# A change to a kernel

A Trainium2 kernel in raw Bass. Each change is traced through the code before it is run; then its result is given, and at the end why.

## The inputs

The reference program's inputs, by name, type and shape:

~~~text
x: float32 [6250, 128]
src: int32 [206250]
dst: int32 [206250]
edge_attr_48: float32 [206250, 48]
L0_gnn_w_self: float32 [128, 128]
L0_gnn_w_neigh: float32 [128, 128]
L0_gnn_b_neigh: float32 [128]
L1_gnn_Wl: float32 [128, 128]
L1_gnn_bl: float32 [128]
L1_gnn_Wr: float32 [128, 128]
L1_gnn_gn_weight: float32 [128]
L1_gnn_gn_bias: float32 [128]
L1_gnn_mean_scale: float32 [128]
L2_gnn_W: float32 [3, 128, 128]
L2_gnn_att_src: float32 [3, 4, 32]
L2_gnn_att_dst: float32 [3, 4, 32]
L2_gnn_bias: float32 [3, 128]
L3_gnn_u: float32 [64, 16]
L3_gnn_W1: float32 [288, 256]
L3_gnn_b1: float32 [256]
L3_gnn_W2: float32 [256, 128]
L3_gnn_b2: float32 [128]
~~~

## The kernel

This version passes the check below. Parts that the changes do not touch are left out, as marked.

~~~python
from collections import namedtuple
from contextlib import ExitStack
import concourse.bass as bass
from concourse import mybir
P = 128
D = 128
HEADS = 4
HC = D // HEADS
HW = HC + 1
AW = HEADS * HW
ROW = AW + HEADS
TW = ROW + HEADS
LAYERS = 3
# ... lines 14 to 18 left out
TG = 7
# ... lines 20 to 22 left out
PARTS = 3
# ... lines 24 to 28 left out
SUB = 2
SUB_SHIFT = 1
UNIT = 16 // SUB
RING = 4 * UNIT
CELL_GROUP = 128 // SUB
PAIR = 2
# ... lines 35 to 47 left out
BOUNDED = "tile indices are clamped to the last tile when the table is made"
Geometry = namedtuple("Geometry", "nodes edges tiles chunks slots blocks rows groups cell_blocks")
def geometry(nodes, edges):
    tiles = -(-nodes // (P * TG)) * TG
    chunks = -(-edges // P)
    slots = -(-(chunks + tiles - 1) // (2 * GROUP)) * 2 * GROUP
    blocks = slots // P if slots % P == 0 else slots // P + 1
    cell_blocks = -(-(chunks + tiles * P // SUB - 1) // P)
    return Geometry(nodes=nodes, edges=edges, tiles=tiles, chunks=chunks, slots=slots,
                    blocks=blocks, rows=blocks * P, groups=slots // GROUP, cell_blocks=cell_blocks)
def build_graph_network(nc, g, a, out):
    NT, NS, NB, NR, NG = g.tiles, g.slots, g.blocks, g.rows, g.groups
    NTG = NT // TG
    KB = g.cell_blocks
    CELL_SLOTS = KB * P // CELL_GROUP
    CG = -(-(g.chunks + NT * P // SUB - 1) // CELL_GROUP)
# ... lines 64 to 66 left out
    FREE = 1
# ... lines 68 to 72 left out
    cell_rows = nc.dram_tensor("cell_rows", [CG, P, BW], BF16).ap()
# ... lines 74 to 80 left out
    with ExitStack() as ctx:
# ... lines 82 to 88 left out
        bank = ctx.enter_context(nc.psum_tensor("bank", [P, 8, 512], F32))
# ... lines 90 to 106 left out
        dst_parts = sb("dst_parts", [P, NT * PARTS * HEADS], BF16)
# ... lines 108 to 134 left out
        bias_row = sb("bias_row", [PARTS, D])
        bias_parts = sb("bias_parts", [PARTS, D], BF16)
        part_ones = sb("part_ones", [PARTS, P], BF16)
        node_bias = sb("node_bias", [P, 2, D])
        att_bias = sb("att_bias", [PARTS, LAYERS, D])
        w_tab = sb("w_tab", [D, LAYERS, TW])
        tab_bias = sb("tab_bias", [PARTS, LAYERS, TW], BF16)
# ... lines 142 to 157 left out
        att_part = scratch_mem[0:PARTS, 0:PARTS * LAYERS * D // 2].bitcast(BF16).rearrange(
            "p (m n d) -> p m n d", m=PARTS, n=LAYERS)
        att_own = over(2 * GW, PARTS, LAYERS, D)
        bias_own = over(2 * GW + LAYERS * D, PARTS, D)
        bias_part = scratch_mem[0:PARTS, PARTS * LAYERS * D // 2:PARTS * (LAYERS + 1) * D // 2].bitcast(BF16).rearrange(
            "p (m d) -> p m d", m=PARTS)
        turned_own, turned_mean = (tr_a, tr_d), (tr_b, tr_e)
# ... lines 165 to 222 left out
        CELL_HOMES, first = [], 0
        for home in (acc, dst_local, src_of):
            n = min(KB - first, (NT * ROW if home is acc else NR) // (2 * P))
            if n:
                CELL_HOMES.append((first, n, home[:, 0:2 * P * n].rearrange("p (k c) -> p k c", k=n)))
            first += n
        assert first == KB
        def cell_row(k):
            for first, n, rows in CELL_HOMES:
                if first <= k < first + n:
                    return rows[:, k - first, :]
# ... lines 234 to 241 left out
        folded = carve(D + 2)
# ... lines 243 to 277 left out
        parts_t = dst_parts[:, :].rearrange("p (t m h) -> p t m h", m=PARTS, h=HEADS)
# ... lines 279 to 281 left out
        def cols(b, t):
            return bank[:, b + t // 4, (t % 4) * P:(t % 4 + 1) * P]
        def by_tile(v):
            return v.rearrange("p (t d) -> p t d", t=TG)
        def table_cols(i, t):
            b = 2 + 3 * (i % 2)
            return bank[:, b + t // 3, t % 3 * TW:(t % 3 + 1) * TW]
        def table_banks(i):
            b = 2 + 3 * (i % 2)
            return (((0, 6), bank[:, b:b + 2, 0:3 * TW].rearrange("p b (t w) -> p b t w", w=TW)),
                    ((6, TG), bank[:, b + 2:b + 3, 0:TW].rearrange("p b (t w) -> p b t w", w=TW)))
# ... lines 293 to 301 left out
        d0 = sems("d0", "begun made cells kept moved0 moved1 moved2 moved3 summed folded joined added keyed")
        d1 = sems("d1", "summed folded joined added")
# ... lines 304 to 311 left out
        n2 = sems("n2", "scaled turned copied product gelu joined gathered_sums colsum centred squares "
                        "summed colvar colroot norm_ready x_done bias_split")
        n3 = sems("n3", "scored weights weighed summed joined elu next turned copied hidden relu "
                        "product added stats_gathered stored")
        st = sems("stats", "x_kept loaded0 loaded1 placed scanned turned copied stored0 stored1 carried "
                           "carry_spread bound_loaded joined x_back")
        att = sems("att", "staged picked rows_loaded turned dst_scored summed added flags0 flags1 "
# ... lines 319 to 322 left out
        CB = CG // BUFS
        LEFT = CG % BUFS
        UNITS = CELL_GROUP // UNIT
        BLOCKS_AT_ONCE = BUFS // PER_BLOCK
        assert CG <= CELL_SLOTS and KB % (BUFS // PER_BLOCK) == 0 and NT % (UNITS - 1) == 0
# ... lines 328 to 332 left out
        BACK_AT, SCALE_AT, ENDS_AT, CROSS_AT = 0, P, GROUP * PARTS * HEADS, GROUP * PARTS * HEADS + 2 * GROUP
# ... lines 334 to 349 left out
        def cell_groups(eng, rounds, step):
            with eng.Fori(0, rounds) as it:
# ... lines 352 to 355 left out
        def over_groups(eng, steps):
# ... lines 357 to 360 left out
            ahead = max(by for _, by in steps)
            for i in range(-ahead, 0):
                run(i)
            if NTG > ahead:
                with eng.Fori(0, NTG - ahead) as i:
                    run(i)
            for i in range(max(NTG - ahead, 0), NTG):
                run(i)
        @block.sync
        def _(sp):
# ... lines 371 to 388 left out
            for dst, src in ((w_self[:, :], a["w_self"]), (w_neigh[:, :], a["w_neigh"]),
# ... lines 390 to 396 left out
                             (bias_row[:, :], a["b_l"].unsqueeze(0).to_broadcast([PARTS, D])),
                             (node_bias[:, 0, :], a["b_neigh"].unsqueeze(0).to_broadcast([P, D])),
                             (node_bias[:, 1, :], a["b2"].unsqueeze(0).to_broadcast([P, D])),
                             (u0[:, :], a["u"][0, :].unsqueeze(1)),
                             (b1[:, :], a["b1"].rearrange("(m k) -> k m", k=P)),
                             (norm_par[:, 0, :], a["gn_weight"].unsqueeze(0).to_broadcast([P, D])),
                             (norm_par[:, 1, :], a["gn_bias"].unsqueeze(0).to_broadcast([P, D])),
                             (norm_par[:, 2, :], a["mean_scale"].unsqueeze(0).to_broadcast([P, D]))):
                sp.dma_start(dst, src).then_inc(pre.weights_loaded, 16)
                weights += 1
            for n in range(LAYERS):
                sp.dma_start(att_bias[:, n, :], a["att_bias"][n, :].unsqueeze(0).to_broadcast([PARTS, D])
# ... lines 409 to 434 left out
            def scan_loads(n, group, q):
# ... lines 436 to 438 left out
                for half in range(2):
                    sp.dma_start(ea_flag[half * EA:(half + 1) * EA, q, :, :],
                                 segment_flags[:, bass.ds(half * EH + r * SCAN, SCAN)].unsqueeze(0)
                                 .to_broadcast([EA, 2, SCAN])).then_inc(st_loaded[q], 16)
            sp.dma_start(bound[:, :], a["dst_line"][EH:EH + 2].unsqueeze(0).to_broadcast([P, 2])
                         ).then_inc(st.bound_loaded, 16)
            sp.wait_ge(d0.joined, CG + 3)
# ... lines 446 to 449 left out
            sp.wait_ge(d1.folded, 2)
            sp.dma_start(cell_mem[BUFS - 1], cells_of(BUFS - 1)).then_inc(cells_moved[BUFS - 1], 16)
            def load_cells(it, f):
                sp.wait_ge(d1.summed, it * BUFS + f + 1)
# ... lines 454 to 463 left out
            with sp.Fori(0, NTG) as i:
# ... lines 465 to 469 left out
            def load_dst(slot):
                sp.dma_start(pick_t, dst_rows[bass.ds(slot, GROUP), :].unsqueeze(0).to_broadcast([P, GROUP, P])
                             ).then_inc(att.rows_loaded, 16)
            def load_flags(slot, b):
                for view, col in ((start_flag, 0), (end_flag, 1)):
                    sp.dma_start(view[:, b, :].rearrange("s (h e) -> s h e", h=HEADS),
                                 change_rows[bass.ds(slot, GROUP), col:col + P].unsqueeze(1)
                                 .to_broadcast([GROUP, HEADS, P])).then_inc(att_flags[b], 16)
                sp.dma_start(masks[:, b, :, :],
                             slot_masks[:, bass.ds(slot + 1, GROUP + 1)].unsqueeze(0)
                             .to_broadcast([HEADS, 3, GROUP + 1])).then_inc(att_flags[b], 16)
# ... lines 481 to 484 left out
            for n in range(LAYERS):
# ... lines 486 to 506 left out
                if n < LAYERS - 1:
                    with sp.Fori(0, NTG) as i:
# ... lines 509 to 515 left out
            with sp.Fori(0, NTG) as i:
                sp.wait_ge(n3.added, i + 1 + FREE)
# ... lines 518 to 521 left out
        def _(pool):
# ... lines 523 to 528 left out
            pool.wait_ge(pre.indexed, 1)
            for k in range(KB):
                pool.indirect_dma_start(cell_row(k), None, edge_cells,
                                        bass.IndirectOffsetOnAxis(chunk_idx[:, k:k + 1], 0)
                                        ).then_inc(pre.cells_gathered, 16)
            pool.wait_ge(pre.edge_flags, 1)
            for k in range(NB):
                pool.indirect_dma_start(sd_row[:, k, :], None, a["chunks"],
                                        bass.IndirectOffsetOnAxis(chunk_idx[:, KB + k:KB + k + 1], 0)
                                        ).then_inc(pre.rows_gathered, 16)
            def scale_sums(s, i):
                pool.wait_ge(s.turned, 2 * i + FREE)
                pool.sem_inc(tick, 1)
                pool.tensor_tensor(sq[:, :, :], acc_t[:, bass.ds(i * TG, TG), 0:D],
                                   inv_degree[:, bass.ds(i * TG, TG)].unsqueeze(2).to_broadcast([P, TG, D]),
                                   ALU.mult).then_inc(s.scaled, 1)
            def node_stats(i):
                for t in range(i * TG, (i + 1) * TG):
                    pool.indirect_dma_start(node_stats_in[:, t, :], None, edge_stats,
                                            bass.IndirectOffsetOnAxis(last_row[:, t:t + 1], 0)
                                            ).then_inc(n3.stats_gathered, 16)
            pool.wait_ge(n1.inverted, 1)
            pool.wait_ge(pre.x_again, 16)
            pool.sem_inc(n1.turned, FREE)
            with pool.Fori(0, NTG) as i:
                scale_sums(n1, i)
                x_group = X[:, bass.ds(i * TG, TG), :]
                pool.tensor_tensor(x_group, x_group, node_bias[:, 0, :].unsqueeze(1).to_broadcast([P, TG, D]),
                                   ALU.add).then_inc(n1.joined, 1)
            pool.wait_ge(n1.turned, 2 * NTG + FREE)
            pool.drain()
            pool.memset(acc[:, :], 0.0).then_inc(n1.cleared, 1)
            pool.wait_ge(d1.added, CG + 2)
            pool.sem_inc(n2.turned, FREE)
            with pool.Fori(0, NTG) as i:
                scale_sums(n2, i)
                x_group = X[:, bass.ds(i * TG, TG), :]
                for m in range(PARTS):
                    pool.tensor_tensor(x_group, x_group, Hp[:, bass.ds(i * TG, TG), m * D:(m + 1) * D], ALU.add)
                    pool.drain()
                pool.tensor_tensor(x_group, x_group, norm_par[:, 1, :].unsqueeze(1).to_broadcast([P, TG, D]),
                                   ALU.add).then_inc(n2.joined, 1)
            pool.wait_ge(n2.norm_ready, 1)
            with pool.Fori(0, NTG) as i:
                x_group = X[:, bass.ds(i * TG, TG), :]
                out_group = acc_t[:, bass.ds(i * TG, TG), 0:D]
                pool.tensor_tensor(out_group, out_group, tr_b[:, 0, :].unsqueeze(1).to_broadcast([P, TG, D]),
                                   ALU.mult)
                pool.drain()
                pool.tensor_tensor(x_group, x_group, out_group, ALU.add).then_inc(n2.x_done, 1)
            for n in range(LAYERS):
                pool.wait_ge(table_stored, (n + 1) * 16 * NTG)
                if n == 0:
                    pool.sem_inc(att.summed, 2 * NBATCH)
                for it in range(PAIRS):
                    for b in range(2):
                        pool.wait_ge(att.staged, n * (NG + 1) + it * 2 + b + 1)
                        for m in range(NBATCH):
                            pool.wait_ge(att.summed, (n * NG + it * 2 + b) * NBATCH + m + 1)
                            pool.sem_inc(tick, 1)
                            last = LAST_REAL if it * 2 + b == NG - 1 else GROUP
                            for k in range(m * BATCH, min((m + 1) * BATCH, last)):
                                at = b * GROUP + k
                                pool.indirect_dma_start(gathered[:, at, :], None, table,
                                                        bass.IndirectOffsetOnAxis(staged_idx[:, at:at + 1], 0)
                                                        ).then_inc(att_gathered[n][b], 16)
                if n == STATS_LAYERS - 1:
                    for stored in st_stored:
                        pool.wait_ge(stored, 32 * (SCANS // 2 + FREE))
                    pool.wait_ge(st.carried, 1)
                    for i in range(NTG):
                        node_stats(i)
        @block.scalar
        def _(act):
# ... lines 603 to 605 left out
            def normalise(i, base, out, rows=x_flat):
                act.wait_ge(ln.coef, base + i + 1)
                act.sem_inc(act_tick, 1)
                for t in range(TG):
                    done = nc.scalar.activation(out(t), rows[:, bass.ds(i * (TG * D) + t * D, D)], ACT.Relu,
                                                scale=ln_coef[:, 0, t:t + 1], bias=ln_coef[:, 1, t:t + 1])
# ... lines 612 to 620 left out
            def keep_turned(s, i):
# ... lines 622 to 624 left out
                nc.scalar.copy(turned_own[i % 2][:, :, :], by_tile(flat(0))).then_inc(s.copied, 1)
                act.wait_ge(s.turned, 2 * i + 2 + FREE)
                nc.scalar.copy(turned_mean[i % 2][:, :, :], by_tile(flat(2))).then_inc(s.copied, 1)
            def table_out(k, i):
                act.wait_ge(tab.product, k * NTG + i + 1)
                act.sem_inc(act_tick, 1)
                for (first, last), sums in table_banks(i):
                    done = nc.scalar.copy(by_bank(H[:, i * TG + first:i * TG + last, :], last - first),
                                          sums[:, :, :, 0:ROW])
                    done = nc.scalar.copy(by_bank(score_t[:, i * TG + first:i * TG + last, :], last - first),
                                          sums[:, :, :, ROW:TW])
                done.then_inc(tab.rows, 1)
            def table_turned(k, i):
                turned = turned_own[i % 2][:, :, :]
# ... lines 639 to 643 left out
                else:
                    nc.scalar.activation(turned, by_tile(flat(0)), ACT.Identity,
                                         bias=minus_one[:, 0:1]).then_inc(tab.copied, 1)
            def table_stage(k, first):
                each_group(((first, 2), (lambda i: table_turned(k, i), 1), (lambda i: table_out(k, i), 0)))
            with act.Fori(0, NTG) as i:
                root(i, 0)
                normalise(i, 0, to_xn)
            for batch in range(-(-2 * KB // 16)):
                first, last = 16 * batch, min(16 * (batch + 1), 2 * KB)
                act.wait_ge(pre.turned_c, batch + 1)
                nc.scalar.copy(key_lo[:, first * P:last * P], (rows_a, rows_b)[batch % 2][:, 0:(last - first) * P]
# ... lines 656 to 698 left out
            with act.Fori(0, NTG) as i:
                gelu(i)
            act.sem_inc(n2.summed, FREE)
            with act.Fori(0, NTG) as i:
# ... lines 703 to 715 left out
            def act_picks(where, slot):
                for k in range(ROUND):
                    nc.scalar.activation(pick_dist[:, k, :], col_index[:, :], ACT.Abs, scale=-1.0,
                                         bias=dst_local[:, bass.ds(slot + k, 1)])
                act.drain()
                nc.scalar.activation(pick[:, where:where + ROUND, :], pick_dist[:, :, :], ACT.Relu, scale=-1.0,
                                     bias=ones[:, 0:1]).then_inc(att.picked, 1)
                act.drain()
            def build_pick_t(rows, part_no):
# ... lines 725 to 728 left out
                nc.scalar.activation(pick_t[:, ks, :], pick_t[:, ks, :], ACT.Abs, bias=minus_part[:, 0:1])
                act.drain()
                nc.scalar.activation(pick_t[:, ks, :], pick_t[:, ks, :], ACT.Relu, scale=-1.0,
                                     bias=ones[:, 0:1]).then_inc(att.turned, 1)
            for n in range(LAYERS):
# ... lines 734 to 751 left out
                def act_group(it, b, head, ahead):
                    g = it * 2 + b
                    if ahead:
                        stage(1 - b, it + b, it * (2 * GROUP) + (b + 1) * GROUP)
                    for q in range(RNG):
# ... lines 757 to 762 left out
                        if ahead and q == 3:
# ... lines 764 to 767 left out
                        if head and not ahead and q == 3:
                            act_exps(n * NG + g + 1, 1 - b)
                        if ahead and q < 2:
# ... lines 771 to 810 left out
            def mlp_relu(i):
                for m in range(2):
                    act.wait_ge(n3.hidden, i * 2 + m + 1)
                    b = 6 * (1 - m)
                    nc.scalar.activation(hid[:, m, :].rearrange("p (c n) -> p c n", c=2),
                                         bank[:, b:b + 2, 0:TG * P // 2], ACT.Relu,
                                         bias=b1[:, m:m + 1]).then_inc(n3.relu, 1)
# ... lines 818 to 820 left out
        def _(pe):
# ... lines 822 to 849 left out
            for batch in range(batches):
                first, last = 16 * batch, min(16 * (batch + 1), 2 * KB)
                if batch >= 2:
                    pe.wait_ge(pre.copied_c, batch - 1)
                for x in range(first, last):
                    mm = pe.transpose((rows_a, rows_b)[batch % 2][:, (x - first) * P:(x - first + 1) * P],
# ... lines 856 to 874 left out
            def combine(width):
                for t in range(2):
                    mm = pe.matmul(bank[:, 6, t * 256:t * 256 + width], place[:, t * P:(t + 1) * P],
                                   folded[:, 0:width], start=True, stop=True)
# ... lines 879 to 884 left out
            pe.sem_inc(d0.folded, 1)
            def make_cells(it, f):
                for u in range(UNITS):
# ... lines 888 to 896 left out
                    if u == 1:
                        pe.wait_ge(d0.folded, it * BUFS + f + 1)
# ... lines 899 to 902 left out
                    if u == 5:
                        pe.wait_ge(d0.folded, it * BUFS + f + 2)
                        pe.wait_ge(d0.added, it * BUFS + f + 2)
# ... lines 906 to 909 left out
            pe.wait_ge(d0.kept, CG * UNITS + 2)
            pe.wait_ge(d0.folded, CG + 1)
            second_stage((CG - 1) % BUFS, (CG - 1) % 2, range(NT), 3 * D + 1).then_inc(d0.summed, 1)
            for k in range(2):
                pe.wait_ge(d0.folded, CG + 2 + k)
                pe.wait_ge(d0.added, CG + 2 + k)
                combine(D + 1).then_inc(d0.joined, 1)
            pe.wait_ge(n1.degrees, 1)
            pe.matmul(bank[:, 7, 0:NT], tri[:, :], degree, start=True, stop=True)
            pe.matmul(bank[:, 7, 64:64 + NT], ones[:, :], degree, start=True, stop=True).then_inc(n1.prefixed, 1)
            pe.wait_ge(pre.shifts_made, 1)
            for m in range(2):
                pe.matmul(ends_before[:, m, 0:1], one_down, end_cols[:, m, 0:1], start=True, stop=True)
                pe.matmul(ends_before[:, m, 1:NB], one_down, end_cols[:, m, 1:NB], start=True, stop=False)
                pe.matmul(ends_before[:, m, 1:NB], one_over, end_cols[:, m, 0:NB - 1], start=False, stop=True
                          ).then_inc(n1.prefixed, 1)
            def turn_two(s, i):
                if i:
                    pe.wait_ge(s.copied, 2 * i)
                for t in range(TG):
                    for m in range(PARTS):
                        mm = pe.matmul(cols(0, t), Hp[:, bass.ds(i * TG + t, 1), m * D:(m + 1) * D]
                                       .rearrange("p o d -> p (o d)"), ident_bf[:, :],
                                       start=m == 0, stop=m == PARTS - 1)
                mm.then_inc(s.turned, 1)
                pe.wait_ge(s.scaled, i + 1)
                for t in range(TG):
                    mm = pe.transpose(cols(2, t), sq[:, t, :], ident[:, :])
                mm.then_inc(s.turned, 1)
            def two_products(s, i, taken, w_own, w_mean, bias):
                own, mean = turned_own[i % 2], turned_mean[i % 2]
                pe.wait_ge(s.copied, 2 * i + 2)
                pe.wait_ge(taken, i + FREE)
                for t in range(TG):
                    if bias is not None:
                        pe.matmul(cols(4, t), part_ones[:, :], bias, start=True, stop=False)
                    pe.matmul(cols(4, t), own[:, t, :], w_own, start=bias is None, stop=False)
                    mm = pe.matmul(cols(4, t), mean[:, t, :], w_mean, start=False, stop=True)
                mm.then_inc(s.product, 1)
            pe.sem_inc(n1.taken, FREE)
            each_group(((lambda i: turn_two(n1, i), 1),
                        (lambda i: two_products(n1, i, n1.taken, w_self[:, :], w_neigh[:, :], None), 0)))
            pe.wait_ge(d1.folded, 2)
            def sum_cells(it, f):
                pe.wait_ge(cells_moved[f], it * 16 + 16 * (stored_cells(f) + FREE + 1))
                pe.wait_ge(d1.folded, it * BUFS + f + 1)
                second_stage(f, f % 2, range(NT // 2), 3 * D)
                pe.wait_ge(d1.folded, it * BUFS + f + 2)
                pe.wait_ge(d1.added, it * BUFS + f + 1)
                combine(D).then_inc(d1.joined, 1)
                second_stage(f, f % 2, range(NT // 2, NT), 3 * D).then_inc(d1.summed, 1)
            cell_groups(pe, CB, sum_cells)
            for f in range(LEFT):
                sum_cells(CB, f)
            pe.wait_ge(d1.folded, CG + 2)
            pe.wait_ge(d1.added, CG + 1)
            combine(D).then_inc(d1.joined, 1)
            pe.wait_ge(pre.masks_ready, 1)
            pe.transpose(bank[0:3 * MASK_ROWS, 7, 2 * P:3 * P], mask_cols[:, :, :].rearrange("p m k -> p (m k)"),
                         ident[:, :]).then_inc(pre.masks_turned, 1)
            pe.wait_ge(d1.added, CG + 2)
            pe.sem_inc(n2.gelu, FREE)
            pe.wait_ge(n2.bias_split, 1)
            each_group(((lambda i: turn_two(n2, i), 1),
                        (lambda i: two_products(n2, i, n2.gelu, w_r[:, :], w_l[:, :], bias_parts[:, :]), 0)))
            for k, sums in enumerate((xc, xn)):
                pe.wait_ge(n2.gathered_sums, k + 1)
                for t in range(TG):
                    mm = pe.matmul(bank[:, 6 + k, 0:D], ones[:, :], sums[:, t, :], start=t == 0, stop=t == TG - 1)
                mm.then_inc(n2.colsum, 1)
            def table_turn(ready, base, k, i):
                pe.wait_ge(ready, base + i + 1)
                if not (isinstance(i, int) and i == 0):
                    pe.wait_ge(tab.copied, k * NTG + i)
                    pe.sem_inc(pe_tick, 1)
                for t in range(TG):
                    mm = pe.transpose(cols(0, t), xn[:, t, :], ident[:, :])
                mm.then_inc(tab.turned, 1)
            def table_product(k, i, n):
                pe.wait_ge(tab.copied, k * NTG + i + 1)
                if i >= 2:
                    pe.wait_ge(tab.rows, k * NTG + i - 1 + FREE)
                for t in range(TG):
                    pe.matmul(table_cols(i, t), part_ones[:, :], tab_bias[:, n, :], start=True, stop=False)
                    mm = pe.matmul(table_cols(i, t), turned_own[i % 2][:, t, :], w_tab[:, n, :], start=False, stop=True)
                mm.then_inc(tab.product, 1)
            def table_rows(ready, base, k, n):
                each_group(((lambda i: table_turn(ready, base, k, i), 1), (lambda i: table_product(k, i, n), 0)))
            pe.sem_inc(tab.rows, FREE)
            pe.sem_inc(tab.parts, FREE)
            table_rows(ln.normed, 2 * NTG + FREE, 0, 0)
            for n in range(LAYERS):
                def score_quarter(j, slot):
                    _, at = nc.values_load_multi_w_load_instructions(
                        offsets[32:33, bass.ds(slot + 4 * j, 4)], engines=[PE_E], min_val=0,
                        max_val=(NT - 1) * PARTS * HEADS, skip_runtime_bounds_check_because=BOUNDED)
                    for k in range(4 * j, 4 * j + 4):
                        mm = pe.matmul(bank[:, 2, k * PARTS * HEADS:(k + 1) * PARTS * HEADS], pick_t[:, k, :],
                                       dst_parts[:, bass.ds(at[k % 4], PARTS * HEADS)], start=True, stop=True)
                    if j == QG - 1:
                        mm.then_inc(att.dst_scored, 1)
                def scan_turn(n, group, q, m):
                    r = n * (NG * 2) + group * 2 + q
                    if m == 0:
                        pe.wait_ge(st.scanned, r + 1 + FREE)
                    pe.wait_ge(st.copied, r * 2 + m + 2 * FREE)
                    pe.sem_inc(pe_tick, 1)
                    for c in range(SCAN_CHUNKS):
                        mm = pe.transpose(bank[:, 0, c * 2 * EA:(c + 1) * 2 * EA],
                                          (ea_max, ea_sum)[m][:, c * P:(c + 1) * P], ident[0:2 * EA, 0:2 * EA])
                    mm.then_inc(st.turned, 1)
                if n == 0:
                    pe.sem_inc(att.added, FREE_REGIONS)
                    pe.sem_inc(st.turned, 2 * FREE)
                    pe.sem_inc(st.copied, 2 * FREE)
                if n == STATS_LAYERS:
# ... lines 1026 to 1045 left out
                    pe.transpose(bank[0:GROUP, 2, CROSS_AT + HEADS:CROSS_AT + 2 * HEADS], cross[:, 1, :],
                                 ident[0:HEADS, 0:HEADS]).then_inc(att.cross_rows, 1)
                def turn_maxima(head):
                    pe.wait_ge(att.maxima, head + 1)
                    pe.sem_inc(pe_tick, 1)
                    for h in range(HEADS):
                        mm = pe.transpose(bank[:, 3, BACK_AT + h * GROUP:BACK_AT + (h + 1) * GROUP],
                                          seg_m[:, h * P:(h + 1) * P], ident[0:GROUP, 0:GROUP])
                    mm.then_inc(att.max_back, 1)
                def spread_scale(head):
                    pe.wait_ge(att.picked, head * RNG + 1)
                    pe.wait_ge(att.used, head + 1)
                    pe.matmul(bank[:, 3, SCALE_AT:SCALE_AT + HEADS], pick[0:1, 0, :], log_scale[:, :],
                              start=True, stop=True).then_inc(att.scale_rows, 1)
                def score_some(first, last, slot, turned):
                    for j in range(first, last):
                        if j % (QG // 2) == 0:
                            pe.wait_ge(att.turned, turned + j // (QG // 2) + 1)
                        score_quarter(j, slot)
                def sum_batch(G, b, m):
                    if m % (ROUND // BATCH) == 0:
                        pe.wait_ge(att.picked, G * RNG + m // (ROUND // BATCH) + 1)
                    pe.wait_ge(att.weighted, G * NBATCH + m + 1)
                    pe.wait_ge(att.added, G * STEPS + m + FREE + (1 if m >= 2 else 0))
                    for k in range(m * BATCH, (m + 1) * BATCH):
                        mm = pe.matmul(region(k)[:, 0:ROW], pick[:, k, :], gathered[:, b * GROUP + k, :],
                                       start=True, stop=True)
                    mm.then_inc(att.summed, 1)
                def pe_group(it, b, head, ahead):
                    g = it * 2 + b
                    G = n * NG + g
                    slot = it * (2 * GROUP) + (b + 2) * GROUP
                    late = 0 if ahead else 3
                    for m in range(NBATCH):
                        sum_batch(G, b, m)
                        if head and m == 2 + late:
                            turn_scores(G + 1)
                        if head and m == 3 + late:
                            turn_ends(G + 1)
                        if head and m == 4 + late:
                            turn_crossings(G + 1)
                        if head and m == min(5 + late, NBATCH - 1):
                            turn_maxima(G + 1)
                        if n < STATS_LAYERS and m in (4, 5):
                            scan_turn(n, g, 0, m - 4)
                        if ahead and m == 5:
                            score_some(0, 2, slot, (G + 2) * 2)
                        if ahead and m == 6:
                            score_some(2, 5, slot, (G + 2) * 2)
                    if head:
                        spread_scale(G + 1)
                    if n < STATS_LAYERS:
                        scan_turn(n, g, 1, 0)
                    if ahead:
                        score_some(5, QG, slot, (G + 2) * 2)
                    if n < STATS_LAYERS:
                        scan_turn(n, g, 1, 1)
                pe.wait_ge(tab.parts, (n + 1) * NTG + FREE)
                score_some(0, QG, 0, n * NG * 2)
                turn_scores(n * NG)
                turn_ends(n * NG)
                turn_crossings(n * NG)
                turn_maxima(n * NG)
                score_some(0, QG, GROUP, (n * NG + 1) * 2)
                spread_scale(n * NG)
# ... lines 1111 to 1117 left out
            pe.sem_inc(n3.added, FREE)
            with pe.Fori(0, NTG) as i:
                pe.wait_ge(n3.next, i + 1)
                pe.sem_inc(pe_tick, 1)
                for t in range(TG):
                    mm = pe.transpose(cols(4, t)[0:EA, :], cat[:, t, 2 * EA:3 * EA], ident[:, :])
                mm.then_inc(n3.turned, 1)
                pe.wait_ge(n3.added, i + FREE)
                pe.sem_inc(pe_tick, 1)
                for t in range(TG):
                    mm = pe.transpose(cols(2, t)[0:2 * EA, :], cat[:, t, 0:2 * EA], ident[:, :])
                mm.then_inc(n3.turned, 1)
                pe.wait_ge(ln.normed, 3 * NTG + i + 1 + FREE)
                for t in range(TG):
                    mm = pe.transpose(cols(0, t), xn[:, t, :], ident[:, :])
# ... lines 1133 to 1144 left out
                for t in range(TG):
                    for m in range(2):
                        mm = pe.matmul(cols(2, t), hid[:, m, t * P:(t + 1) * P], w2[:, m, :],
# ... lines 1148 to 1150 left out
        def _(dve):
# ... lines 1152 to 1182 left out
            dve.tensor_tensor(merge_at, merge_at, slot_no[:, 0:NB].unsqueeze(1).to_broadcast([P, 2, NB]), ALU.add)
# ... lines 1184 to 1191 left out
            for t, (first, width) in enumerate(((0, KB), (KB, NB))):
                dve.tensor_tensor(hot_hi[:, :, first:first + width],
                                  col_index[:, 0:width].unsqueeze(1).to_broadcast([P, NB, width]),
                                  merge_hi[:, t, :].unsqueeze(2).to_broadcast([P, NB, width]), ALU.is_equal)
            then()
            for t in range(2):
                done = dve.tensor_tensor(hot_lo[:, t * NB:(t + 1) * NB, :],
                                         col_index[:, :].unsqueeze(1).to_broadcast([P, NB, P]),
                                         merge_lo[:, t, :].unsqueeze(2).to_broadcast([P, NB, P]), ALU.is_equal)
# ... lines 1201 to 1217 left out
            for first, last in ((0, KB), (KB, SLOTS)):
                dve.tensor_tensor_scan(upto[:, first:last], ones[:, first:last], total[:, first:last], -1.0,
# ... lines 1220 to 1287 left out
            with dve.Fori(0, NTG - 1) as i:
# ... lines 1289 to 1292 left out
            for first, n, rows in CELL_HOMES:
                done = dve.tensor_tensor(rows[:, :, 0:P], rows[:, :, 0:P],
                                         tmp[:, first:first + n].unsqueeze(2).to_broadcast([P, n, P]), ALU.subtract)
# ... lines 1296 to 1300 left out
            dve.memset(w_tab[:, :, 0:AW], 0.0)
            dve.tensor_copy(w_tab[:, :, AW:TW], bank[:, 4:4 + LAYERS, 0:2 * HEADS])
# ... lines 1303 to 1319 left out
            dve.tensor_tensor(dst_row[:, :, 0:P], dst_row[:, :, 0:P],
                              tmp[:, KB:SLOTS].unsqueeze(2).to_broadcast([P, NB, P]), ALU.subtract)
# ... lines 1322 to 1335 left out
            dve.tensor_scalar(offsets[32:33, 0:NR], rows_b[32:33, 0:NR], float(PARTS * HEADS), None, ALU.mult
# ... lines 1337 to 1344 left out
            dve.memset(folded[:, :], 0.0).then_inc(d0.begun, 1)
            then()
            def put_sum(group, joined, added, width):
# ... lines 1348 to 1351 left out
                dve.wait_ge(added[0], added[1])
                rows = acc[:, bass.ds(at[0], 2 * ROW)].rearrange("p (t w) -> p t w", t=2)[:, :, 0:width]
                dve.tensor_tensor(rows, rows, bank[:, 6, :].rearrange("p (t w) -> p t w", t=2)[:, :, 0:width], ALU.add
                                  ).then_inc(added[0], 1)
            def fold(group, b, summed, width):
                dve.tensor_scalar(place[:, :], col256[:, :], rel_node[:, bass.ds(group, 1)], None, ALU.is_equal)
                dve.wait_ge(summed[0], summed[1])
                done = dve.tensor_reduce(folded[:, 0:D], bank[:, 4 + b, 0:3 * D].rearrange("p (m f) -> p f m", m=PARTS),
                                         AX.X, ALU.add)
                if width > D:
                    done = dve.tensor_copy(folded[:, D:width], bank[:, 4 + b, 3 * D:2 * D + width])
# ... lines 1363 to 1365 left out
            dve.sem_inc(d0.added, 1)
            def hot_cells(it, f):
# ... lines 1368 to 1373 left out
                for u in range(UNITS):
                    dve.wait_ge(d0.cells, it * (BUFS * UNITS) + f * UNITS + u + 1)
                    for x, hot, width in ((1, hot_src, P), (0, hot_cell, CELLS)):
                        shape, first = [P, UNIT // PAIR, width, PAIR], u * UNIT % RING // PAIR
                        made = dve.tensor_tensor(
                            hot[:, first:first + UNIT // PAIR, :, :],
                            key_line[:, 0:width * PAIR].rearrange("p (c t) -> p c t", t=PAIR).unsqueeze(1)
                            .to_broadcast(shape),
                            now[:, f % 2, x, u * UNIT:(u + 1) * UNIT].rearrange("p (s t) -> p s t", t=PAIR)
                            .unsqueeze(2).to_broadcast(shape), ALU.is_equal)
                    made.then_inc(d0.made, 1)
                    if u == 1:
                        put_sum(group, (d0.joined, group + 1), (d0.added, group + 1), D + 1)
                    if u == 4:
                        fold(group, f % 2, (d0.summed, group + 1), D + 1).then_inc(d0.folded, 1)
# ... lines 1389 to 1393 left out
            for k in range(3):
                put_sum(CG + k, (d0.joined, CG + 1 + k), (d0.added, CG + 1 + k), D + 1)
                if k < 2:
                    fold(CG + k, (CG + k) % 2, (d0.summed, CG + 1 + k), D + 1).then_inc(d0.folded, 1)
            dve.wait_ge(d0.added, CG + 4)
# ... lines 1399 to 1416 left out
            def join_streams():
# ... lines 1418 to 1421 left out
                carry = [carry_row[:, m * EA:(m + 1) * EA].unsqueeze(1).to_broadcast([P, TG, EA]) for m in range(2)]
                with dve.Fori(0, NTG) as i:
                    rows = node_stats_in[:, bass.ds(i * TG, TG), :]
                    mine, far = (on_bound[:, m, bass.ds(i * TG, TG)].unsqueeze(2).to_broadcast([P, TG, EA])
# ... lines 1426 to 1438 left out
            dve.memset(part_ones[:, :], 1.0)
# ... lines 1440 to 1449 left out
            for m in range(PARTS):
# ... lines 1451 to 1455 left out
                dve.scalar_tensor_tensor(out=bias_own[:, :], in0=bias_part[:, m, :], scalar=ident[0:PARTS, m:m + 1],
# ... lines 1457 to 1460 left out
            dve.memset(tab_bias[:, :, :], 0.0)
            dve.tensor_copy(w_tab[:, :, 0:AW].rearrange("k n (h c) -> k n h c", h=HEADS)[:, :, :, 0:HC],
                            w_att[:, :, :].rearrange("k n (h c) -> k n h c", h=HEADS))
            for m in range(PARTS):
# ... lines 1465 to 1469 left out
                dve.scalar_tensor_tensor(out=att_own[:, :, :], in0=att_part[:, m, :, :], scalar=ident[0:PARTS, m:m + 1],
                                         in1=att_own[:, :, :], op0=ALU.mult, op1=ALU.add)
                then()
            bias_heads = tab_bias[:, :, 0:AW].rearrange("k n (h c) -> k n h c", h=HEADS)
# ... lines 1474 to 1486 left out
            with dve.Fori(0, NTG - 1) as i:
# ... lines 1488 to 1494 left out
            dve.memset(folded[:, :], 0.0).then_inc(d1.folded, 2)
            dve.sem_inc(d1.added, 1)
# ... lines 1497 to 1536 left out
            def join_cells(it, f):
                group = it * BUFS + f
                put_sum(group + 2, (d1.joined, group + 1), (d1.added, group + 1), D)
                fold(group + 2, f % 2, (d1.summed, group + 1), D).then_inc(d1.folded, 1)
# ... lines 1541 to 1543 left out
            put_sum(CG + 2, (d1.joined, CG + 1), (d1.added, CG + 1), D)
            dve.wait_ge(d1.added, CG + 2)
# ... lines 1546 to 1549 left out
            def keep_both(i):
# ... lines 1551 to 1553 left out
                dve.tensor_copy(turned_own[i % 2][:, :, :], by_tile(flat(0))).then_inc(n2.copied, 1)
# ... lines 1555 to 1574 left out
            def centre(i):
                out_group = acc_t[:, bass.ds(i * TG, TG), 0:D]
                return dve.tensor_tensor(out_group, out_group, tr_b[:, 2, :].unsqueeze(1).to_broadcast([P, TG, D]),
# ... lines 1578 to 1585 left out
            if NTG > 2:
                with dve.Fori(0, NTG - 2) as i:
# ... lines 1588 to 1605 left out
            def table_parts(k, i):
# ... lines 1607 to 1610 left out
                for part_no in range(1, PARTS):
# ... lines 1612 to 1630 left out
            edp = bank[:, 2, 0:GROUP * PARTS * HEADS].rearrange("p (s m h) -> p h s m", m=PARTS, h=HEADS)
            back = bank[:, 3, BACK_AT:BACK_AT + P].rearrange("p (h s) -> p h s", h=HEADS)
            grp = bank[0:GROUP, 3, :]
            for n in range(LAYERS):
# ... lines 1635 to 1686 left out
                def shift_scores(head, b, slot):
# ... lines 1688 to 1693 left out
                    dve.tensor_tensor(group_rows(b)[:, :, AW:ROW].rearrange("p s h -> p h s"), back,
                                      last_edge[:, bass.ds(slot, GROUP)].unsqueeze(1)
                                      .to_broadcast([P, HEADS, GROUP]), ALU.mult).then_inc(att.used, 1)
                def rescale(G, slot):
# ... lines 1698 to 1700 left out
                    then()
                    dve.wait_ge(att.scale, G + 1)
                    first = acc[:, bass.ds(at[0], AW)].rearrange("p (h c) -> p h c", h=HEADS)
                    dve.tensor_tensor(first, first, old_scale[:, :].unsqueeze(2).to_broadcast([P, HEADS, HW]),
                                      ALU.mult).then_inc(att.added, 1)
                    dve.wait_ge(att.prob, G + 1)
                tile_at = [None] * BATCH
                def weigh(G, b, m):
                    batch_rows = group_rows(b)[:, m * BATCH:(m + 1) * BATCH, 0:AW].rearrange("p s (h c) -> p s h c", h=HEADS)
                    dve.tensor_tensor(batch_rows, batch_rows,
                                      prob[:, :, m * BATCH:(m + 1) * BATCH].rearrange("p h s -> p s h").unsqueeze(3)
                                      .to_broadcast([P, BATCH, HEADS, HW]), ALU.mult).then_inc(att.weighted, 1)
                def add_batch(G, slot, m):
                    _, at = nc.values_load_multi_w_load_instructions(
                        offsets[0:1, bass.ds(slot + m * BATCH, BATCH)], engines=[DVE_E], min_val=0,
                        max_val=(NT - 1) * ROW, skip_runtime_bounds_check_because=BOUNDED)
                    dve.wait_ge(att.summed, (G + 2) * NBATCH + m + 1)
                    dve.sem_inc(dve_tick, 1)
                    for k in range(BATCH):
                        row = acc[:, bass.ds(at[k], ROW)]
                        then()
                        done = dve.tensor_tensor(row, row, region(m * BATCH + k), ALU.add)
                    done.then_inc(att.added, 1)
                def dve_group(it, b, head, ahead):
                    g = it * 2 + b
                    G = n * NG + g
                    slot = it * (2 * GROUP) + b * GROUP
                    use = it + b
                    rescale(G, slot)
                    weigh(G, b, 0)
                    weigh(G, b, 1)
                    late = 0 if ahead else 3
                    for m in range(NBATCH):
                        if m + 2 < NBATCH:
                            weigh(G, b, m + 2)
                        add_batch(G, slot, m)
                        if head and m == 0 + late:
                            score_edges(G + 1, 1 - b, use)
                        if head and m == 1 + late:
                            first_scans(G + 1, 1 - b, use)
                        if head and m == 2 + late:
                            carries(G + 1, 1 - b)
                        if head and m == 3 + late:
                            last_scans(G + 1, 1 - b)
                        if head and m == min(5 + late, NBATCH - 1):
                            shift_scores(G + 1, 1 - b, slot + GROUP)
                        if n < STATS_LAYERS and m in (2, 6):
                            scan_edges(n, g, m // 4)
                if n == STATS_LAYERS:
                    join_streams()
                score_edges(n * NG, 0, 0)
                first_scans(n * NG, 0, 0)
                carries(n * NG, 0)
                last_scans(n * NG, 0)
                shift_scores(n * NG, 0, 0)
                for it in range(PAIRS - 1):
                    for b in range(2):
                        dve_group(it, b, True, True)
                dve_group(PAIRS - 1, 0, True, False)
                dve_group(PAIRS - 1, 1, False, False)
                then()
                dve.wait_ge(att.dst_scored, (n + 1) * NG)
                if n == STATS_LAYERS - 1:
# ... lines 1764 to 1767 left out
                dve.tensor_tensor(att_w[:, 2, :, :], acc_t[:, :, AW:ROW],
                                  no_edge_far.unsqueeze(2).to_broadcast([P, NT, HEADS]), ALU.add)
# ... lines 1770 to 1775 left out
                dve.tensor_tensor(att_w[:, 2:4, :, :], att_w[:, 2:4, :, :],
                                  att_w[:, 1, :, :].unsqueeze(1).to_broadcast([P, 2, NT, HEADS]),
# ... lines 1778 to 1785 left out
                dve.tensor_tensor(att_w[:, 4:6, :, :], att_w[:, 2:4, :, :],
                                  att_w[:, 1, :, :].unsqueeze(1).to_broadcast([P, 2, NT, HEADS]),
                                  ALU.mult).then_inc(n3.weighed, 1)
                then()
                def weigh_sums(i):
                    sums = heads(acc_t[:, bass.ds(i * TG, TG), :])[:, :, :, 0:HC]
                    dve.tensor_tensor(sums, sums, att_w[:, 4, bass.ds(i * TG, TG), :].unsqueeze(3)
                                      .to_broadcast([P, TG, HEADS, HC]), ALU.mult)
                    own = xc[:, :, :].rearrange("p t (h c) -> p t h c", h=HEADS)
                    dve.tensor_tensor(own, heads(H[:, bass.ds(i * TG, TG), :])[:, :, :, 0:HC],
                                      att_w[:, 5, bass.ds(i * TG, TG), :].unsqueeze(3)
                                      .to_broadcast([P, TG, HEADS, HC]), ALU.mult)
# ... lines 1798 to 1813 left out
            def mlp_rows(i):
# ... lines 1815 to 1826 left out
                dve.tensor_tensor(cat[:, :, 0:2 * EA], node_stats_in[:, bass.ds(i * TG, TG), :],
                                  has_edge[:, bass.ds(i * TG, TG)].unsqueeze(2).to_broadcast([P, TG, 2 * EA]),
                                  ALU.mult)
                then()
                dve.tensor_tensor(cat[:, :, 2 * EA:3 * EA], cat[:, :, 0:EA],
                                  inv_degree[:, bass.ds(i * TG, TG)].unsqueeze(2).to_broadcast([P, TG, EA]),
                                  ALU.mult).then_inc(n3.next, 1)
                norm_coef(i, 3 * NTG)
            def join_rows(i):
# ... lines 1836 to 1840 left out
                dve.tensor_tensor(x_group, x_group, node_bias[:, 1, :].unsqueeze(1).to_broadcast([P, TG, D]), ALU.add)
                then()
            def mlp_out(i):
                x_group = X_LAST[:, bass.ds(i * TG, TG), :]
                dve.wait_ge(n3.product, i + 1)
                dve.tensor_tensor(x_group, x_group, by_tile(flat(2)), ALU.add).then_inc(n3.added, 1)
# ... lines 1847 to 1851 left out
def kernel(x, src, dst, edge_attr_48, L0_gnn_w_self, L0_gnn_w_neigh, L0_gnn_b_neigh, L1_gnn_Wl, L1_gnn_bl,
# ... lines 1853 to 1861 left out
    pad_node = g.tiles * P - 1
# ... lines 1863 to 1867 left out
    arrays = {
        "x": padded(x, g.tiles * P, 0), "chunks": chunks,
# ... lines 1870 to 1884 left out
    out = nc.dram_tensor("out_x", (g.tiles * P, D), F32, kind="ExternalOutput").ap()
# ... lines 1886 to 1888 left out
~~~

## The check

Each version is built for the chip and then run in the instruction-level simulator with its race detector on. The run must end, and the outputs must be finite and agree with the reference within bounds. A version can fail by a data race, a semaphore race, a deadlock, NaN or inf, wrong values, a read of memory that it has not written, or a refusal by the build. The simulator fills memory that was never written with NaN and refuses most reads of bytes that still belong to an earlier tile. The race detector takes semaphore waits and drains, with what follows from them, as order. Queue order serves between TensorE's matmuls and transposes, except in the row-tile case below; on another engine it does not order a compute instruction's write after an earlier compute instruction's read, whatever the distance. It also counts as data races, when nothing orders them, two engines on one PSUM bank and 32-partition quadrant, reads included; two matmuls from different row tiles of one tiling mode into one bank and quadrant; and two Pool instructions in which different Q7 cores both read or both write the same 16 partitions, the cores being counted from each operand's start partition. A wait on an engine's compute instruction covers its earlier compute instructions. Most reads of SBUF or PSUM bytes last written under another tensor's name are refused, padding included.

## Change 1, to the kernel above

~~~diff
--- before.py
+++ after.py
@@ -1075,7 +1075,7 @@
                     g = it * 2 + b
                     G = n * NG + g
                     slot = it * (2 * GROUP) + (b + 2) * GROUP
-                    late = 0 if ahead else 3
+                    late = 3
                     for m in range(NBATCH):
                         sum_batch(G, b, m)
                         if head and m == 2 + late:
@@ -1729,7 +1729,7 @@
                     rescale(G, slot)
                     weigh(G, b, 0)
                     weigh(G, b, 1)
-                    late = 0 if ahead else 3
+                    late = 3
                     for m in range(NBATCH):
                         if m + 2 < NBATCH:
                             weigh(G, b, m + 2)
~~~

### Trace

1. Hunk 1, `pe_group`: `late` is 3 for every group, so `turn_scores`, `turn_ends`, `turn_crossings` and `turn_maxima` of G+1 move later when `ahead` is true. It touches PSUM banks 2 and 3. Hunk 2, `dve_group`: the same for `score_edges`, `first_scans`, `carries`, `last_scans` and `shift_scores`. No shapes or increments change.

2. Sizes. `back` views `BACK_AT:BACK_AT + P` as HEADS by s, and `turn_maxima` fills HEADS * GROUP columns, so GROUP = 32. `scan_edges(n, g, m // 4)` at m in (2, 6) fits NBATCH = 8 and BATCH = 4. `score_quarter` takes 4 slots, so QG = 8. Scores fill bank 2 columns 0 to 383. `ENDS_AT` is 384 and `CROSS_AT` is 448. The printed crossing transpose goes to `bank[0:GROUP, 2, CROSS_AT + HEADS:...]`, so bank 2 also holds the crossing rows and, by its offset straight after the scores, the ends.

3. New placement for an ahead group, G = 0. PE: `turn_scores(1)` at m=5, `turn_ends(1)` at m=6, `turn_crossings(1)` and `turn_maxima(1)` at m=7, since min(8, 7) = 7. DVE: `score_edges` at m=3, `first_scans` at 4, `carries` at 5, `last_scans` at 6, `shift_scores` at 7. The unmoved lines are `if ahead and m == 5: score_some(0, 2, ...)` and `if ahead and m == 6: score_some(2, 5, ...)`.

4. Can PE and DVE now lock each other? With two free regions, the `att.added` wait of `sum_batch` at m >= 2 needs `add_batch(m-2)`. Its `att.weighted` wait needs `weigh(m)`, issued at DVE step m-2 before that step's helpers. So PE m=6 needs DVE work of m=4, while `carries` at DVE m=5 would need PE m=6. PE m=7 needs DVE add 5, issued before `carries`. This chain advances between these two engines.

5. ACT is less visible. `if head and not ahead and q == 3: act_exps(...)` is printed, but the place of `act_exps` in ahead groups is left out. `shift_scores` now follows `add_batch(7)`, which needs the picks of the last round. If ACT asked for G+1's exponentials before those picks it would stall; the printed lines do not show that.

6. Do the new `score_some(0, 2)` writes at m=5 hit `edp` of group 1 while DVE still reads it? DVE reads it in `score_edges(1)`, now at m=3 after `add_batch(3)`, and `sum_batch(5)` does not cover that. `turn_scores(1)` stands earlier in the same PE step; its body is left out, but its input is the result of `score_edges`. Its producer wait would cover the `edp` read, so this place appears ordered.

7. Does anything order the reads of `turn_ends(1)`'s output before `score_some(2, 5)` at m=6? PE issues the ends transposes and then, in the same m step, matmuls `bank[:, 2, k * PARTS * HEADS:...]` for j = 2. `score_some` waits only when `j % (QG // 2) == 0`, thus at j = 4. For j = 2 and 3 there is no wait at all; j = 4 waits on `att.turned`, which announces ACT's `pick_t`, not consumption of the ends. The consumer can read only after `turn_ends` completes, precisely while these matmuls write all four quadrants of bank 2. Different columns give no protection: the Trainium skill says that two engines on one bank and quadrant collide whatever the address.

8. The old order closed this. With `late = 0`, ends were turned at m=3, crossings at m=4, and `turn_maxima` at m=5 ran just before `score_some(0, 2)`. Its `pe.wait_ge(att.maxima, head + 1)` came after the scans that consumed ends and crossings. Now that wait is at m=7, after five of eight quarters have been written.

9. Remaining writes. `score_some(5, QG)` follows `spread_scale`, whose `att.used` wait covers `shift_scores`, and follows `turn_maxima`; that quarter stays safe. In the group with `head` true and `ahead` false no `score_some` runs, and `late` was already 3 there. That explains why 3 was safe only there.

10. Weighing: the bank 2 overlap arises in the first ahead group and recurs in each one, with no printed wait between the matmuls and the reader of the ends. A stall through ACT's unseen `act_exps` is the second possibility. Column ranges stay disjoint, so wrong values rank lower. The forecast is a data race on PSUM bank 2, TensorE writes against the reads of the turned ends.

Verdict before the run: it fails with a data race (chance of passing: 5 in 100).

### Result

The version failed with a data race.

~~~text
PsumBankConflict: PSUM bank conflict (core 0): DVE READ(bank) and the earlier PE WRITE(bank) both use PSUM bank 2, partitions 0-31, and nothing orders them: the earlier instruction is PE instruction #13666 and engine DVE is only synchronized with PE instructions through #13657.
Prior Instruction I-36763 :  PE Matmult out=[dt.float32@bank_set+1216:[[4096, 128], [1, 12]]] in=[dt.bfloat16@dst_parts_set:R[PE_tmp_36761][[588, 128], [1, 12]], dt.bfloat16@arena_set+48912:[[52008, 128], [1, 128]]] start_tensor_calc=True stop_tensor_calc=True tile_size=(128, 128) tile_position=(0, 0) 
Current Instruction I-89031 : DVE TensorScalarPtr wait:S[att_ends]>=2 out=[dt.float32@carry_f_set+1:[[33, 4], [1, 32]]] in=[dt.float32@masks_set+132:[[198, 4], [1, 32]], dt.float32@carry_f_set:[[33, 4], [1, 1]], dt.float32@bank_set+1408:[[4096, 4], [1, 32]]] op0=AluOpType.add reverse0=False op1=AluOpType.max reverse1=False apply_transpose=False is_tensor_scalar_addr=False is_scalar_tensor_tensor=True is_tensor_tensor_scan=True negate_second_output=False 
~~~

## Trying a fix

Step 7 found it. DVE, waiting on `att_ends` >= 2, reads `bank_set+1408`, bank 2 column 384 (`ENDS_AT`). PE's unordered #13666 writes `bank_set+1216`, column 192, thus k = 16 in `score_some(2, 5)`; DVE knows PE only through #13657. All early quarters need step 8's `att.maxima` wait first.

~~~diff
--- before.py
+++ after.py
@@ -1089,8 +1089,6 @@
                         if n < STATS_LAYERS and m in (4, 5):
                             scan_turn(n, g, 0, m - 4)
-                        if ahead and m == 5:
-                            score_some(0, 2, slot, (G + 2) * 2)
-                        if ahead and m == 6:
-                            score_some(2, 5, slot, (G + 2) * 2)
+                        if ahead and m == NBATCH - 1:
+                            score_some(0, 5, slot, (G + 2) * 2)
                     if head:
                         spread_scale(G + 1)
~~~

All five quarters now follow `turn_maxima`, whose `att.maxima` wait should cover the scans that read ends and crossings. The order is that of the printed prologue, and both `late = 3` lines stay. Order and counts of `att.turned` waits are kept. The main risk is a hidden deadlock: ACT may wait for the exponentials of G+1 before it serves the statistics copies that `scan_turn` needs. The left-out lines do not settle that, so passing is likely but not sure. Chance of passing: 66 in 100.

The patched version passed the check.

The run confirms the cure with both `late = 3` lines kept, and no stall in ACT; it was not run on a chip. That `att.maxima` covers the readers rests on left-out lines. "All early quarters need step 8's `att.maxima` wait first" is false: quarters 0 and 1, at m = 5, stood before `turn_ends(1)` at m = 6, so DVE's wait on `att_ends` already ordered its read of the ends after them. Moving them adds more order than this race needed.

## Why change 1 failed

The rule that decides the case, from the message and the Trainium skill's PSUM page alike, is one engine per bank and quadrant at a time, whatever the columns. Before the change, the wait on `att.maxima` in `turn_maxima` at m = 5 stood ahead of all the group's bank 2 score matmuls. The skill measures overlapping TensorE writes and VectorE reads as `PSUM_COLLISION` with wrong data. A chip would be exposed whenever the two overlap; not run.

The trace in hindsight. Steps 7 and 8 hold and decided it. Step 9 has a slip: `score_some(5, QG)` writes three quarters, j = 5 to 7, not one; they do follow the wait on `att.maxima`. Recounted: 32 * 3 * 4 = 384 score columns, `CROSS_AT` 448, and five quarters written before `turn_maxima`.

The message identifies the reader as DVE; step 7 said only "the consumer". Step 5's ACT stall and step 6's unseen body of `turn_scores` rested on left-out lines. The first run stopped at the race and left the stall open. The patched version keeps `late = 3` in both functions and ran to the end, so the later helpers cause no deadlock there. It also moves `score_some(0, 2)` away from m = 5, so step 6's placement was not run to the end.

To carry over. When steps are moved within a software pipeline sharing a PSUM bank, check which wait kept the other engine's reads of that bank ahead of the next TensorE writes, and whether it still stands before them. Writes that come before those reads are safe as well, if a wait of the reader covers them; disjoint columns do not help.
